# Filler matmuls on the tensor engine during the start-up weight transposes, with one new semaphore wait

A Trainium2 kernel in raw Bass, reviewed for correctness before it was run.

## The reference

~~~python
import numpy as np
import jax
import jax.numpy as jnp
def _softmax(x, axis=-1):
    return jax.nn.softmax(x, axis=axis)
def _gelu(x):
    return jax.nn.gelu(x, approximate=True)
def _silu(x):
    return jax.nn.silu(x)
def _sigmoid(x):
    return jax.nn.sigmoid(x)
def _layernorm(x, axis=-1, eps=1e-05):
    m = jnp.mean(x, axis=axis, keepdims=True)
    v = jnp.var(x, axis=axis, keepdims=True)
    return (x - m) / jnp.sqrt(v + eps)
def _scatter_add(tgt, idx, src, axis=0):
    return tgt.at[idx].add(src)
def _segment_sum(src, seg, n):
    return jax.ops.segment_sum(src, seg, n)
kernel_name = 'mk_macaron_d1_jaxref_r4_01ad4f'
def setup_inputs(seed: int=0):
    np.random.seed(seed)
    _w = jnp.asarray
    def _L0_attn_setup():
        import math
        import jax, jax.numpy as jnp
        import numpy as np
        B, S, D = (4, 512, 256)
        def _complex_proj(x, W, b):
            p = jnp.einsum('bsd,ed->bse', x, W) + b
            p = p.reshape(*x.shape[:-1], x.shape[-1], 2)
            return (p[..., 0], p[..., 1])
        key = jax.random.key(seed)
        ks = jax.random.split(key, 9)
        sd = 1.0 / math.sqrt(D)
        return {'hidden_states': jax.random.normal(ks[0], (B, S, D), jnp.float32), 'Wq': jax.random.normal(ks[1], (2 * D, D), jnp.float32) * sd, 'bq': jax.random.normal(ks[2], (2 * D,), jnp.float32) * 0.01, 'Wk': jax.random.normal(ks[3], (2 * D, D), jnp.float32) * sd, 'bk': jax.random.normal(ks[4], (2 * D,), jnp.float32) * 0.01, 'Wv': jax.random.normal(ks[5], (2 * D, D), jnp.float32) * sd, 'bv': jax.random.normal(ks[6], (2 * D,), jnp.float32) * 0.01, 'Wo': jax.random.normal(ks[7], (D, 2 * D), jnp.float32) * sd, 'bo': jax.random.normal(ks[8], (D,), jnp.float32) * 0.01}
    _L0_attn_in = _L0_attn_setup()
    def _L0_ffn_setup():
        import jax, jax.numpy as jnp
        import numpy as np
        BLOCK = 16
        _GRID = jnp.array([0.0, 0.5, 1.0, 1.5, 2.0, 3.0, 4.0, 6.0], dtype=jnp.float32)
        _MID = jnp.array([0.25, 0.75, 1.25, 1.75, 2.5, 3.5, 5.0], dtype=jnp.float32)
        def fp4_quant_dequant(x):
            shape = x.shape
            xb = x.reshape(shape[:-1] + (shape[-1] // BLOCK, BLOCK))
            scale = jnp.max(jnp.abs(xb), axis=-1, keepdims=True) / 6.0
            scale = jnp.maximum(scale, jnp.float32(1e-12))
            xn = xb / scale
            idx = jnp.searchsorted(_MID, jnp.abs(xn))
            q = _GRID[idx] * jnp.sign(xn) * scale
            return q.reshape(shape)
        def fp4_linear(x, w):
            xq = fp4_quant_dequant(x)
            wq = fp4_quant_dequant(w)
            return jnp.einsum('bsk,nk->bsn', xq, wq)
        key = jax.random.key(seed)
        k1, k2, k3, k4 = jax.random.split(key, 4)
        H, I = (256, 704)
        x = jax.random.normal(k1, (4, 1024, H), dtype=jnp.float32)
        w_gate = jax.random.normal(k2, (I, H), dtype=jnp.float32) * 0.02
        w_up = jax.random.normal(k3, (I, H), dtype=jnp.float32) * 0.02
        w_down = jax.random.normal(k4, (H, I), dtype=jnp.float32) * 0.02
        return {'x': x, 'w_gate': w_gate, 'w_up': w_up, 'w_down': w_down}
    _L0_ffn_in = _L0_ffn_setup()
    _d = {'L0_attn_hidden_states': _L0_attn_in['hidden_states'], 'L0_attn_Wq': _L0_attn_in['Wq'], 'L0_attn_bq': _L0_attn_in['bq'], 'L0_attn_Wk': _L0_attn_in['Wk'], 'L0_attn_bk': _L0_attn_in['bk'], 'L0_attn_Wv': _L0_attn_in['Wv'], 'L0_attn_bv': _L0_attn_in['bv'], 'L0_attn_Wo': _L0_attn_in['Wo'], 'L0_attn_bo': _L0_attn_in['bo'], 'L0_ffn_w_gate': _L0_ffn_in['w_gate'], 'L0_ffn_w_up': _L0_ffn_in['w_up'], 'L0_ffn_w_down': _L0_ffn_in['w_down']}
    _x0 = _d['L0_attn_hidden_states']
    _d['L0_attn_hidden_states'] = jax.random.normal(jax.random.fold_in(jax.random.key(seed), 1), (2, 2048, 256), dtype=_x0.dtype)
    del _x0
    return _d
def reference(L0_attn_hidden_states, L0_attn_Wq, L0_attn_bq, L0_attn_Wk, L0_attn_bk, L0_attn_Wv, L0_attn_bv, L0_attn_Wo, L0_attn_bo, L0_ffn_w_gate, L0_ffn_w_up, L0_ffn_w_down):
    def _L0_attn_ref(hidden_states, Wq, bq, Wk, bk, Wv, bv, Wo, bo):
        import math
        import jax, jax.numpy as jnp
        import numpy as np
        B, S, D = (4, 512, 256)
        def _complex_proj(x, W, b):
            p = jnp.einsum('bsd,ed->bse', x, W) + b
            p = p.reshape(*x.shape[:-1], x.shape[-1], 2)
            return (p[..., 0], p[..., 1])
        dim = hidden_states.shape[-1]
        qr, qi = _complex_proj(hidden_states, Wq, bq)
        kr, ki = _complex_proj(hidden_states, Wk, bk)
        vr, vi = _complex_proj(hidden_states, Wv, bv)
        scale = 1.0 / math.sqrt(dim)
        scores = (jnp.einsum('bsd,btd->bst', qr, kr) + jnp.einsum('bsd,btd->bst', qi, ki)) * scale
        w = jax.nn.softmax(scores, axis=-1)
        o_r = jnp.einsum('bst,btd->bsd', w, vr)
        o_i = jnp.einsum('bst,btd->bsd', w, vi)
        out = jnp.stack([o_r, o_i], axis=-1).reshape(*hidden_states.shape[:-1], 2 * dim)
        return jnp.einsum('bse,de->bsd', out, Wo) + bo
    def _L0_ffn_ref(x, w_gate, w_up, w_down):
        import jax, jax.numpy as jnp
        import numpy as np
        BLOCK = 16
        _GRID = jnp.array([0.0, 0.5, 1.0, 1.5, 2.0, 3.0, 4.0, 6.0], dtype=jnp.float32)
        _MID = jnp.array([0.25, 0.75, 1.25, 1.75, 2.5, 3.5, 5.0], dtype=jnp.float32)
        def fp4_quant_dequant(x):
            shape = x.shape
            xb = x.reshape(shape[:-1] + (shape[-1] // BLOCK, BLOCK))
            scale = jnp.max(jnp.abs(xb), axis=-1, keepdims=True) / 6.0
            scale = jnp.maximum(scale, jnp.float32(1e-12))
            xn = xb / scale
            idx = jnp.searchsorted(_MID, jnp.abs(xn))
            q = _GRID[idx] * jnp.sign(xn) * scale
            return q.reshape(shape)
        def fp4_linear(x, w):
            xq = fp4_quant_dequant(x)
            wq = fp4_quant_dequant(w)
            return jnp.einsum('bsk,nk->bsn', xq, wq)
        gate = fp4_linear(x, w_gate)
        y = fp4_linear(x, w_up)
        h = jax.nn.silu(gate) * y
        return fp4_linear(h, w_down)
    x = L0_attn_hidden_states
    x = x + 0.5 * _L0_ffn_ref(_layernorm(x, axis=-1), L0_ffn_w_gate, L0_ffn_w_up, L0_ffn_w_down)
    x = x + _L0_attn_ref(_layernorm(x, axis=-1), L0_attn_Wq, L0_attn_bq, L0_attn_Wk, L0_attn_bk, L0_attn_Wv, L0_attn_bv, L0_attn_Wo, L0_attn_bo)
    x = x + 0.5 * _L0_ffn_ref(_layernorm(x, axis=-1), L0_ffn_w_gate, L0_ffn_w_up, L0_ffn_w_down)
    return x
_drawn_inputs = setup_inputs
def setup_inputs(seed=0):
    import zlib
    import numpy as np
    out = dict(_drawn_inputs(seed))
    spreads = {}
    factors = {'L0_attn_bq': 35.959, 'L0_attn_bk': 64.0, 'L0_attn_bv': 3.854, 'L0_attn_bo': 5.913}
    for name, (base, spread) in spreads.items():
        noise = np.random.default_rng([zlib.crc32(name.encode()), seed]).standard_normal(out[name].shape)
        drawn = base * np.exp(spread * noise) if base else spread * noise
        out[name] = jnp.asarray(drawn.astype(out[name].dtype))
    for name, factor in factors.items():
        out[name] = (out[name] * factor).astype(out[name].dtype)
    return out
~~~

## The kernel before

This version passed the check below.

Parts that the change does not touch are left out, as marked.

~~~python
from contextlib import ExitStack
import numpy as np
import concourse.bass as bass
from concourse import mybir
F32 = mybir.dt.float32
F32R = mybir.dt.float32r
ALU = mybir.AluOpType
ACT = mybir.ActivationFunctionType
AX_X = mybir.AxisListType.X
P = 128
BLOCK = 16
SIX = 6.0
TINY = 1e-12
EPS = 1e-5
ROUND = float(2 ** 22)
INV_SIX_UP = float(np.float32(1.0 / 6.0) * np.float32(1.0 + 2.0 ** -22))
def between(c, first, last):
    return first <= c <= last if isinstance(c, int) else True
def macaron_kernel(nc, x_in, wq, bq, wk, bk, wv, bv, wo, bo, w_gate, w_up, w_down, out):
    T, D = x_in.shape
    I = w_gate.shape[0]
    E = wq.shape[0]
    B = 2
    S = T // B
    NT = T // P
    NS = S // P
    KD = D // P
    KE = E // P
    G = 2 * I
    GT = G // P
    Z = I + D
    ZB = Z // BLOCK
    HB = I // BLOCK
    HK = I // P
    HR = I - HK * P
    NG = S // 512
    QT = 4
    NQ = NT // QT
    HQ = NQ // B
    CH = NS
    VH = NS // 2
    RING = CH + 6
    LAST_ORDER = (2, 0, 1, 3)
    SCORES_ALONE = {HQ - 1: (7,), NQ - 1: (5, 9, 13)}
    PR = 4
    VW = 2 * D + 2
    ROOT = float(np.sqrt(D))
    SCALE = 1.0 / float(np.sqrt(D))
    LEAD = 4
    FREE_FROM = NT - 2 * 5
    NCH = NT + LEAD
    NW = 6
    assert HR == 64 and G == GT * P and GT * D == 4 * I and E == 4 * P and NS == 16
    ctx = ExitStack()
    with ctx:
        def sb(name, shape, dt=F32, at=ctx):
            return at.enter_context(nc.sbuf_tensor(name, shape, dt))
        def ps(name, shape):
            return ctx.enter_context(nc.psum_tensor(name, shape, F32))
        def sem(name):
            return ctx.enter_context(nc.semaphore(name))
# ... lines 62 to 65 left out
        wd_hl = sb("wd_hl", [P, HK + 1, 2 * D], F32R)
        neg_ident = sb("neg_ident", [P, P], F32R)
        m_hi = sb("m_hi", [P, KD, D], F32R)
        m_lo = sb("m_lo", [P, KD, D], F32R)
# ... lines 70 to 91 left out
        rounded = sb("rounded", [P, Z], at=ffn)
        grid = sb("grid", [P, Z], at=ffn)
        zq = sb("zq", [P, Z + HR], at=ffn)
        amax = sb("amax", [P, ZB], at=ffn)
# ... lines 96 to 144 left out
        bank5 = ps("bank5", [P, 5, 512])
        bank2 = ps("bank2", [P, 2, 512])
        bank_b = ps("bank_b", [P, 512])
        bank4 = bank5[:, 0:4, :]
        bank_a = bank5[:, 4, :]
        value_banks = (bank_a, bank_b[:])
        out_banks = (bank5[:, 3, :], bank5[:, 4, :], bank2[:, 0, :], bank_b[:])
        shift_bank = bank5[:, 2, :]
        flat5 = bank5[:].rearrange("p a n -> p (a n)")
# ... lines 154 to 156 left out
        dn_last = bank4[:, 1, 0:D]
        wabs = (flat5[:, 3 * 512:3 * 512 + I], bank2[:].rearrange("p a n -> p (a n)")[:, 0:I])
        m_bank = bank4[:, 2, :]
        woT_bank = (bank_b[:], bank2[:, 0, :])
        nv_bank = bank_b[:]
        rk_sum, bv_sum = bank4[:, 2, 0:D], bank4[:, 2, D:2 * D]
        bq_sum = bank2[:, 0, 0:1 + KD]
        bq_row = xjunk[0:1].rearrange("p a d -> p (a d)")[:, 0:D + 1]
        ident_set, ident_done, half_set, neg_set = (sem("ident_set"), sem("ident_done"), sem("half_set"),
# ... lines 166 to 169 left out
        x_in_s = [sem(f"x_in{n}") for n in range(len(x_parts))]
        wc = {k: sem("w_" + k) for k in ("amax", "up", "neg", "inv", "y", "y_pool", "abs", "rnd", "grid", "q", "T", "hi",
                                         "sub", "lo")}
        aw = {k: sem("aw_" + k) for k in ("bcast", "bk", "row", "row_s", "woT", "woT_s", "m", "m_hi", "m_sub", "m_lo", "nv", "nv_hi",
# ... lines 174 to 229 left out
        def T_bank(k):
            return bank5[:, 0:2, :] if k == NT - 2 else bank2[:]
        def early(k):
            return isinstance(k, int) and k < 0
        def yabs_of(f, k, lo, hi):
            return yabs_sb[:, lo:hi] if early(k) or f and (at(k, 0) or at(k, 1)) else yabs[:, lo:hi]
        def keys_bank(b, g):
            if b:
                return bank5[:, 0:2, :]
            return (bank5[:, 3:5, :], bank2[:], bank5[:, 2:4, :], bank2[:])[g]
        def query_bank(n, e):
            if e == 0:
                return bank5[:, 0, :]
            return bank2[:, 1, :] if n else bank5[:, 1, :]
        def top_bank(n):
            return bank2[:, 1, :] if n == HQ - 1 else bank5[:, 1, :]
        def keys_input(b, g, a):
            return xn[:, a, :] if b else xk[:, 4 * g + a, :]
# ... lines 248 to 274 left out
        Y_MADE = {0: ("y", 1), 1: ("y_pool", 1), 2: ("y_pool", 2), 3: ("y", 2), 4: ("y", 3), 5: ("y_pool", 3)}
        SCALED = (1, 2, 3, 3, 4, 4)
        groups = list(weight_groups())
        G1 = sum(n_pieces < NW for *_, n_pieces in groups)
        def group_bank(n, hi_dst):
            if n < G1:
                return (bank4[:, 0, :], bank4[:, 1, :], bank_b[:])[n % 3][:, 0:hi_dst.shape[1]]
            return (bank_b[:], bank2[:, 0, :])[(n - G1) % 2].rearrange("p (a d) -> p a d", d=D)
        def down_groups(c):
            return {-1: (G1, G1 + 1), 0: (G1 + 2,)}.get(c, ())
# ... lines 285 to 322 left out
        def _(pool):
# ... lines 324 to 366 left out
            def weight_q(i):
                c = slice(i * I, (i + 1) * I)
                pool.wait_ge(wc["neg"], SCALED[i])
                pool.wait_ge(wc["grid"], i + 1)
                last = nc.gpsimd.tensor_tensor(out=blocks(wraw[:, c]), in0=blocks(wgrid[:, i % 2, :]),
                                               in1=spread(wsm[:, 2, i * HB:(i + 1) * HB], HB), op=ALU.mult)
# ... lines 373 to 398 left out
            def ffn_step(f):
# ... lines 400 to 409 left out
                def quantised(k, par):
# ... lines 411 to 418 left out
                    for lo, hi, to in pieces:
                        nb = (hi - lo) // BLOCK
                        last = nc.gpsimd.tensor_tensor(out=blocks(zq[:, to:to + hi - lo]), in0=blocks(grid[:, lo:hi]),
                                                       in1=spread(s_neg[:, par, lo // BLOCK:hi // BLOCK], nb),
                                                       op=ALU.mult)
# ... lines 424 to 530 left out
        def _(dve):
# ... lines 532 to 549 left out
            def weight_scales(n, first, last):
                c = slice(first * HB, last * HB)
                nc.vector.tensor_reduce(out=wsm[:, 0, c], in_=blocks(wraw[:, first * I:last * I]), axis=AX_X,
                                        op=ALU.max, apply_absolute_value=True).then_inc(wc["amax"], 1)
                dve.wait_ge(wc["amax"], n)
                nc.vector.tensor_scalar(out=wsm[:, 1, c], in0=wsm[:, 0, c], scalar1=TINY * SIX, scalar2=INV_SIX_UP,
# ... lines 556 to 568 left out
            def weight_grid(i):
# ... lines 570 to 573 left out
                if i:
                    dve.wait_ge(wc["grid"], i)
                nc.vector.scalar_tensor_tensor(out=wrnd[:], in0=wabs_i, scalar=ROUND, in1=wy[:, i % 2, :],
                                               op0=ALU.max, op1=ALU.add).then_inc(wc["rnd"], 1)
# ... lines 578 to 580 left out
                nc.vector.scalar_tensor_tensor(out=wgrid[:, i % 2, :], in0=wabs_i, scalar=ROUND, in1=wrnd[:],
                                               op0=ALU.max, op1=ALU.subtract).then_inc(wc["grid"], 1)
            def row_term(t):
                if t:
# ... lines 585 to 596 left out
            def ffn_step(f):
# ... lines 598 to 602 left out
                def scales(k, par):
# ... lines 604 to 609 left out
                    nc.vector.tensor_reduce(out=amax[:, n], in_=blocks(z[:, lo:hi]), axis=AX_X, op=ALU.max,
                                            apply_absolute_value=True).then_inc(amax_done, 1)
                    dve.wait_ge(amax_done, number(f, k))
                    nc.vector.scalar_tensor_tensor(out=s_up[:, n], in0=amax[:, n], scalar=TINY * SIX,
# ... lines 614 to 622 left out
                def to_grid(k):
# ... lines 624 to 635 left out
                    if f or between(k, 1 - LEAD, NT - 1):
                        dve.wait_ge(zq_done, number(f, k) - 1)
                    nc.vector.scalar_tensor_tensor(out=grid[:, lo:hi], in0=abs_k, scalar=ROUND,
                                                   in1=rounded[:, lo:hi], op0=ALU.max,
                                                   op1=ALU.subtract).then_inc(grid_done, 1)
# ... lines 641 to 678 left out
                def lower_first(k, par):
                    dve.wait_ge(hi_done, number(f, k))
                    nc.vector.tensor_tensor(out=T_lo[:, par, 0:4, :],
                                            in0=bank2[:, 0, :].rearrange("p (n t) -> p n t", t=P),
                                            in1=T_hi[:, par, 0:4, :].bitcast(F32),
                                            op=ALU.subtract).then_inc(first_lo, 1)
# ... lines 685 to 696 left out
                def quantised_late(k, par):
                    dve.wait_ge(grid_done, number(f, k))
                    dve.wait_ge(T_done, number(f, k - 1))
                    nc.vector.tensor_tensor(out=blocks(zq[:, 0:I]), in0=blocks(grid[:, 0:I]),
                                            in1=spread(s_neg[:, par, 0:HB], HB), op=ALU.mult)
                    nc.vector.tensor_tensor(out=blocks(zq[:, I:I + HR]), in0=blocks(grid[:, I - HR:I]),
                                            in1=spread(s_neg[:, par, HB - HR // BLOCK:HB], HR // BLOCK),
                                            op=ALU.mult).then_inc(zq_done, 1)
# ... lines 705 to 970 left out
        def _(act):
            act.wait_ge(half_set, 1)
            nc.scalar.activation(warm[:], mhalf[:, 0:1], ACT.Silu)
            act.wait_ge(ident_done, 1)
            nc.scalar.activation(neg_ident[:], ident[:], ACT.Copy, scale=-1.0).then_inc(neg_set, 1)
            def upper_group(n):
                _, hi_dst, lo_dst, _ = groups[n]
                act.wait_ge(wc["T"], n + 1)
                nc.scalar.activation(hi_dst, group_bank(n, hi_dst), ACT.Copy).then_inc(wc["hi"], 1)
            def lower_group(n):
                _, hi_dst, lo_dst, _ = groups[n]
                act.wait_ge(wc["sub"], n + 1)
                nc.scalar.activation(lo_dst, group_bank(n, hi_dst), ACT.Copy).then_inc(wc["lo"], 1)
            def weight_abs(i):
                made, count = Y_MADE[i]
                act.wait_ge(wc[made], count)
                if i >= 2:
                    act.wait_ge(wc["grid"], i - 1 if i < 5 else i)
                nc.scalar.activation(wabs[i % 2 if i < 4 else 0], wy[:, i % 2, :], ACT.Abs,
                                     scale=ROUND).then_inc(wc["abs"], 1)
# ... lines 991 to 1012 left out
            def query_row():
                act.wait_ge(aw["row"], 1)
                act.wait_ge(x_var, 8)
                nc.scalar.activation(bq_row, bank2[0:1, 0, 0:D + 1], ACT.Copy).then_inc(aw["row_s"], 1)
            def query_bias():
                act.wait_ge(aw["bq"], 1)
# ... lines 1019 to 1348 left out
            p_upper(n - 1, CH - 2)
            normalise(0)
            p_upper(n - 1, CH - 1)
            exponential(n, 0)
            absolute(-4)
            p_upper(n, 0)
            normalise(1)
            for c in range(1, 4):
                exponential(n, c)
                p_upper(n, c)
            chain_upper(-4, 0)
            chain_rest(-4, 0)
            absolute(-3)
            normalise(2)
            for c in range(4, 9):
                exponential(n, c)
                p_upper(n, c)
            absolute(-2)
            normalise(3)
            exponential(n, 9)
            chain_upper(-3, 1)
            p_upper(n, 9)
            exponential(n, 10)
            exponential(n, 11)
            chain_rest(-3, 1)
            for c in range(12, CH):
                exponential(n, c)
            nc.scalar.activation(warm[:], mhalf[:, 0:1], ACT.Silu)
            silu_gate(0)
            chain_upper(-2, 0)
            absolute(-1)
            normalise(4)
            p_upper(n, 10)
            chain_rest(-2, 0)
            p_upper(n, 11)
            p_upper(n, 12)
            silu_gate(1)
            absolute(0)
            normalise(5)
            p_upper(n, 13)
            chain_upper(-1, 1)
            p_upper(n, 14)
            p_upper(n, 15)
            chain_rest(-1, 1)
            silu_gate(2)
            ffn_rounds(step2, 0)
        @block.tensor
        def _(pe):
            def transpose(dst, src):
                return nc.tensor.transpose(dst, src, ident[:])
            def transpose_to(dst, src, first):
                return nc.tensor.matmul(dst, lhsT=src, rhs=ident[:], is_transpose=True, start=first, stop=True,
                                        skip_group_check=True)
            pe.wait_ge(ident_done, 1)
            def product(dst, left, right, first=True):
                for j in range(KE):
                    last = nc.tensor.matmul(dst, lhsT=left[:, j, :], rhs=right[:, j, :],
                                            start=first and j == 0, stop=j == KE - 1, skip_group_check=True)
                return last
            def key_query_product():
                pe.wait_ge(qk_in, 16 * 2)
                product(m_bank[:, 0:D], wq_s[:, :, 0:P], wk_s[:, :, 0:D])
            def key_query_rest(j):
                last = nc.tensor.matmul(m_bank[:, D:2 * D], lhsT=wq_s[:, j, P:2 * P], rhs=wk_s[:, j, 0:D],
                                        start=False, stop=j == KE - 1, skip_group_check=True)
                if j == KE - 1:
                    last.then_inc(aw["m"], 1)
            def key_query_lower():
                pe.wait_ge(aw["m_hi"], 1)
                nc.tensor.matmul(m_bank, lhsT=neg_ident[:], rhs=m_hi[:].rearrange("p a d -> p (a d)"), start=False,
                                 stop=True, skip_group_check=True).then_inc(aw["m_sub"], 1)
            def query_row():
                pe.wait_ge(aw["bk"], 1)
                product(bank2[0:1, 0, 0:D + 1], b3[:, 0, :].unsqueeze(2),
                        wk_s[:, :, 0:D + 1]).then_inc(aw["row"], 1)
            def query_bias():
                pe.wait_ge(aw["row_s"], 1)
                one = ident[0:1, 0:1]
                cols = [bq_row[:, D:D + 1].to_broadcast([1, P])] + [bq_row[:, e * P:(e + 1) * P] for e in range(KD)]
                for n, col in enumerate(cols):
                    last = nc.tensor.matmul(bq_sum[:, n:n + 1], lhsT=col, rhs=one, start=n == 0, stop=True,
                                            skip_group_check=True)
                last.then_inc(aw["bq"], 1)
            def transpose_wo(n):
                pe.wait_ge(wo_in, 16)
                for j in (2 * n, 2 * n + 1):
                    for ft in range(KD):
                        last = transpose(woT_bank[n][:, (j % 2) * D + ft * P:(j % 2) * D + (ft + 1) * P],
                                         wo_s[:, ft, :].rearrange("f (p j) -> f j p", j=KE)[:, j, :])
                last.then_inc(aw["woT"], 1)
            def value_output_product(dt):
                if dt == 0:
                    pe.wait_ge(aw["woT_s"], 2)
                    pe.wait_ge(wv_in, 16)
                product(nv_bank[:, dt * D:(dt + 1) * D], wv_s[:, :, dt * P:(dt + 1) * P], woT,
                        dt == 0).then_inc(aw["nv"], 1)
            def value_output_lower():
                pe.wait_ge(aw["nv_hi"], 1)
                nc.tensor.matmul(nv_bank.rearrange("p (a d) -> p a d", d=D), lhsT=neg_ident[:], rhs=nv[:, :, 0:D],
                                 start=False, stop=True, skip_group_check=True).then_inc(aw["nv_sub"], 1)
            def key_bias_row():
                pe.wait_ge(aw["bcast"], 1)
                product(rk_sum, bkB, wq_s).then_inc(aw["rows"], 1)
            def value_bias_row():
                product(bv_sum, bvB, woT, False).then_inc(aw["rows"], 1)
            def weight_lower(n):
                _, hi_dst, _, _ = groups[n]
                pe.wait_ge(wc["hi"], n + 1)
                nc.tensor.matmul(group_bank(n, hi_dst), lhsT=neg_ident[:], rhs=hi_dst, start=False, stop=True,
                                 skip_group_check=True).then_inc(wc["sub"], 1)
            def transpose_group(n):
                srcs, hi_dst, _, pieces = groups[n]
                pe.wait_ge(wc["q"], pieces)
                if n < G1:
                    if n >= 3:
                        pe.wait_ge(wc["lo"], n - 2)
                elif n == G1:
                    pe.wait_ge(aw["nv_lo"], 1)
                elif n == G1 + 1:
                    pe.wait_ge(aw["bq_s"], 2)
                elif n == G1 + 2:
                    pe.wait_ge(wc["lo"], n - 1)
                to = group_bank(n, hi_dst)
                for a, src in enumerate(srcs):
                    dst = (to[:, a * P:(a + 1) * P] if n < G1 else
                           to[:, a // KD, (a % KD) * P:(a % KD + 1) * P])
                    last = transpose_to(dst, src, a == 0)
                last.then_inc(wc["T"], 1)
            pe.wait_ge(neg_set, 1)
            def gate_up(par, part):
                lo, hi = ((0, 512), (512, 1024), (1024, G))[part]
                terms = [(T, kd, w) for kd in range(KD)
                         for T, w in ((T_hi, w1_hi), (T_hi, w1_lo), (T_lo, w1_hi))]
                for n, (T, kd, w) in enumerate(terms):
                    last = nc.tensor.matmul(gu[:, lo:hi], lhsT=T[:, par, HK + kd, :], rhs=w[:, kd, lo:hi],
                                            start=n == 0, stop=n == len(terms) - 1)
                if part == 1:
                    last.then_inc(gate_done, 1)
                if part == 2:
                    last.then_inc(gu_done, 1)
            def project_down_first(par, dn):
                terms = [(k, half) for k in range(HK) for half in (0, D)]
                for n, (k, half) in enumerate(terms):
                    nc.tensor.matmul(dn, lhsT=T_hi[:, par, k, :], rhs=wd_hl[:, k, half:half + D],
                                     start=n == 0, stop=False)
            def project_down_rest(par, dn):
                terms = [(T_hi, HK + KD, HK, half) for half in (0, D)] + [(T_lo, k, k, 0) for k in range(HK)]
                for n, (T, k, wk, half) in enumerate(terms):
                    last = nc.tensor.matmul(dn, lhsT=T[:, par, k, :], rhs=wd_hl[:, wk, half:half + D],
                                            start=False, stop=n == len(terms) - 1)
                last.then_inc(dn_done, 1)
            def transpose_chain(f, c):
                pe.wait_ge(zq_done, number(f, c))
                x_cols = [(HK + kd, Z + HR - D + kd * P) for kd in range(KD)]
                cols = x_cols
                if hidden(c):
                    cols = [(n, n * P) for n in range(HK)] + ([] if late(c) else x_cols) + [(HK + KD, HK * P)]
                for m, (n, col) in enumerate(cols):
                    last = transpose_to(T_bank(c)[:, n // 4, (n % 4) * P:(n % 4 + 1) * P],
                                        zq[:, col:col + P], m == 0 or n == 4)
                last.then_inc(T_done, 1)
            def chain_lower(f, c, par):
                pe.wait_ge(hi_done, number(f, c))
                if hidden(c):
                    for bank in range(1 if by_vector(f, c) else 0, 2):
                        last = nc.tensor.matmul(bank2[:, bank, :], lhsT=neg_ident[:],
                                                rhs=T_hi[:, par, 4 * bank:4 * bank + 4, :],
                                                start=False, stop=True, skip_group_check=True)
                else:
                    last = nc.tensor.matmul(bank2[:, 1, P:3 * P], lhsT=neg_ident[:],
                                            rhs=T_hi[:, par, HK:HK + KD, :],
                                            start=False, stop=True, skip_group_check=True)
                last.then_inc(sub_done, 1)
            def ffn_step(f):
                def step(c, par):
                    gated = c + 3 < NT
                    extra = f == 0
                    pe.wait_ge(lo_done, number_lo(f, c) - 1)
                    if extra and c == -1:
                        query_bias()
                        value_output_lower()
                    if gated:
                        pe.wait_ge(gu_read, NT * f + c + 3)
                        gate_up(1 - par, 0)
                    if gated and c < 0:
                        gate_up(1 - par, 1)
                        gate_up(1 - par, 2)
                    if extra and c == 0:
                        transpose_group(G1 + 2)
                        pe.wait_ge(wc["lo"], G1 + 2)
                    if by_vector(f, c - 1):
                        pe.wait_ge(first_lo, vector_lowers(f, c - 1))
                    if f and c == 0:
                        pe.wait_ge(x_att, NT - QT + 1)
                    transpose_chain(f, c)
                    if extra and c == -2:
                        pe.wait_ge(aw["woT_s"], 2)
                        query_row()
                        value_output_product(0)
                    if extra and c == -1:
                        transpose_group(G1)
                    if extra and c == 0:
                        weight_lower(G1 + 2)
                    if gated and c >= 0:
                        gate_up(1 - par, 1)
                    if extra and c == NT - 3:
                        pe.wait_ge(gu_read, NT)
                        key_bias_row()
                    chain_lower(f, c, par)
                    if extra and c == -2:
                        value_output_product(1)
                    if extra and c == -1:
                        transpose_group(G1 + 1)
                        weight_lower(G1)
                        weight_lower(G1 + 1)
                    if gated and c >= 0:
                        gate_up(1 - par, 2)
                    if hidden(c):
                        if f and c == 0:
                            pe.wait_ge(x_att, NT)
                        if f or c:
                            pe.wait_ge(down_done, (NT - 1) * f + c)
                        else:
                            pe.wait_ge(wc["lo"], len(groups))
                        project_down_first(par, dn)
                        pe.wait_ge(lo_done, number_lo(f, c))
                        if by_vector(f, c):
                            pe.wait_ge(first_lo, vector_lowers(f, c))
                        project_down_rest(par, dn)
                def last_two():
                    pe.wait_ge(gu_read, NT * (f + 1))
                    transpose_chain(f, NT - 2)
                    if f == 0:
                        transpose_keys(0, 0)
                    down_late(0, dn)
                    transpose_chain(f, NT - 1)
                    down_late_rest(0, dn)
                    down_late(1, dn_last)
                    down_late_rest(1, dn_last)
                def down_late(par, dn):
                    pe.wait_ge(late_hi, 2 * f + par + 1)
                    if par == 0:
                        pe.wait_ge(down_done, (NT - 1) * f + NT - 2)
                    for k in range(HK):
                        if k == 4:
                            pe.wait_ge(hi_done, number(f, NT - 2 + par))
                        for half in (0, D):
                            nc.tensor.matmul(dn, lhsT=T_hi[:, par, k, :], rhs=wd_hl[:, k, half:half + D],
                                             start=k == 0 and half == 0, stop=False)
                def down_late_rest(par, dn):
                    terms = [(T_lo, k, k, 0) for k in range(HK)] + [(T_hi, HK + KD, HK, half) for half in (0, D)]
                    for n, (T, k, wk, half) in enumerate(terms):
                        if n in (0, 4):
                            pe.wait_ge(late_lo, 4 * f + 2 * par + 1 + n // 4)
                        last = nc.tensor.matmul(dn, lhsT=T[:, par, k, :], rhs=wd_hl[:, wk, half:half + D],
                                                start=False, stop=n == len(terms) - 1)
                    last.then_inc(dn_done, 1)
                return step, last_two
            def transpose_keys(b, g):
                if b:
                    pe.wait_ge(xk2_done, 4 * (g + 1))
                else:
                    pe.wait_ge(xk_done, 4 * (g + 1))
                to = keys_bank(b, g)
                for kd in range(KD):
                    for a in range(4):
                        last = transpose(to[:, kd, a * P:(a + 1) * P], keys_input(b, g, a)[:, kd * P:(kd + 1) * P])
                last.then_inc(kT_done, 1)
            def rounds(f, first):
                step, last_two = ffn_step(f)
                for c in range(first, NT - 2):
                    step(c, c % 2)
                last_two()
            key_query_product()
            key_query_rest(0)
            transpose_group(0)
            transpose_group(1)
            key_query_rest(1)
            weight_lower(0)
            weight_lower(1)
            key_query_rest(2)
            transpose_group(2)
            transpose_group(3)
            key_query_rest(3)
            weight_lower(2)
            weight_lower(3)
            key_query_lower()
            transpose_group(4)
            transpose_group(5)
            transpose_chain(0, -4)
            weight_lower(4)
            weight_lower(5)
            chain_lower(0, -4, 0)
            pe.wait_ge(wc["lo"], G1)
            pe.wait_ge(lo_done, number_lo(0, -4))
            gate_up(0, 0)
            gate_up(0, 1)
            pe.wait_ge(aw["m_lo"], 1)
            gate_up(0, 2)
            transpose_chain(0, -3)
            transpose_wo(0)
            chain_lower(0, -3, 1)
            transpose_wo(1)
            rounds(0, -2)
            def queries(n):
                b, g = n // HQ, n % HQ
                pe.wait_ge(klo_done, b * NG + g + 1)
                if n == HQ:
                    pe.wait_ge(m_done, HQ)
                elif n:
                    pe.wait_ge(top_done, tops(n - 1, CH - 2))
                cols = slice(g * QT * P, (g + 1) * QT * P)
                terms = [(m, kk, kd) for kd in range(KD)
                         for m, kk in ((m_hi, k_hi), (m_hi, k_lo), (m_lo, k_hi))]
                for e in range(KD):
                    if n == 0 and e == 1:
                        pe.wait_ge(x_last, 1)
                    for i, (m, kk, kd) in enumerate(terms):
                        last = nc.tensor.matmul(query_bank(n, e), lhsT=m[:, kd, e * P:(e + 1) * P],
                                                rhs=kk[:, kd, cols], start=i == 0, stop=i == len(terms) - 1)
                    last.then_inc(q_done, 1)
            def values(b, h):
                pe.wait_ge(klo_done, b * NG + h // 2 + 1)
                if h >= 2:
                    pe.wait_ge(vlo_done, VH * b + h - 1)
                elif b:
                    pe.wait_ge(x_att, NS)
                elif h:
                    pe.wait_ge(down_done, NT - 1)
                for a in range(2):
                    t = slice((2 * h + a) * P, (2 * h + a + 1) * P)
                    terms = [(kk, kd, half) for kd in range(KD)
                             for kk, half in ((k_hi, 0), (k_hi, D), (k_lo, 0))]
                    for i, (kk, kd, half) in enumerate(terms):
                        last = nc.tensor.matmul(value_bank(h)[:, a, :], lhsT=kk[:, kd, t],
                                                rhs=nv[:, kd, half:half + D], start=i == 0 and a == 0,
                                                stop=i == len(terms) - 1, skip_group_check=True)
                last.then_inc(v_done, 1)
            def scores(n, c):
                pe.wait_ge(qlo_done, KD * (n + 1))
                pe.wait_ge(klo_done, NG + NG if n >= HQ else c // 4 + 1)
                if c == 1 and n and n != HQ:
                    pe.wait_ge(m_done, n)
                if c >= 2:
                    pe.wait_ge(evac_done, CH * n + c - 1)
                if c >= 3:
                    pe.wait_ge(top_done, tops(n, c - 2))
                t = slice(c * P, (c + 1) * P)
                terms = [(kk, q, kd) for kd in range(KD)
                         for kk, q in ((k_hi, q_hi), (k_hi, q_lo), (k_lo, q_hi))]
                for i, (kk, q, kd) in enumerate(terms):
                    last = nc.tensor.matmul(score_bank(c), lhsT=kk[:, kd, t], rhs=q[:, kd, :],
                                            start=i == 0, stop=i == len(terms) - 1)
                last.then_inc(s_done, 1)
            def transpose_top(n):
                pe.wait_ge(top_done, tops(n, CH - 1))
                for a in range(QT):
                    last = transpose_to(top_bank(n)[:, a * P:(a + 1) * P], top[:, a * P:(a + 1) * P], a == 0)
                last.then_inc(topT_done, 1)
            def spread_shift(n):
                pe.wait_ge(sh_done, n + 1)
                if n:
                    pe.wait_ge(diff_done, CH * n)
                else:
                    pe.wait_ge(klo_done, NG)
                for a in range(QT):
                    last = transpose_to(shift_bank[:, a * P:(a + 1) * P],
                                        shift[:, a:a + 1].to_broadcast([P, P]), a == 0)
                last.then_inc(spread_done, 1)
            def weighted_values(n, c):
                g = CH * n + c
                pe.wait_ge(plo_done, g + 1)
                if c == 0 and n % HQ == 0:
                    pe.wait_ge(vlo_done, VH * (n // HQ + 1))
                    if n == 0:
                        pe.wait_ge(ones_set, 1)
                ends = n == NQ - 1 and c == CH - 1
                for a in LAST_ORDER if ends else range(QT):
                    if c == 0 and n:
                        pe.wait_ge(x_att, QT * (n - 1) + a + 1)
                    q = slice(a * P, (a + 1) * P)
                    o = out_banks[a]
                    hi, lo = upper_buf(n, c), lower_buf(n, c)
                    nc.tensor.matmul(o[:, 0:D + 2], lhsT=hi[:, q], rhs=v_hl[:, c, 0:D + 2],
                                     start=c == 0, stop=False, skip_group_check=True)
                    nc.tensor.matmul(o[:, 0:D], lhsT=hi[:, q], rhs=v_hl[:, c, D + 2:],
                                     start=False, stop=False, skip_group_check=True)
                    last = nc.tensor.matmul(o[:, 0:D + 2], lhsT=lo[:, q], rhs=v_hl[:, c, 0:D + 2],
                                            start=False, stop=c == CH - 1, skip_group_check=True)
                    if ends and a == LAST_ORDER[0]:
                        last.then_inc(pv_first, 1)
                last.then_inc(pv_done, 1)
            queries(0)
            transpose_keys(0, 1)
            value_bias_row()
            values(0, 0)
            values(0, 1)
            pe.wait_ge(aw["rows_s"], 2)
            transpose_keys(0, 2)
            values(0, 2)
            scores(0, 0)
            pe.wait_ge(klo_done, 2)
            transpose_keys(0, 3)
            scores(0, 1)
# ... lines 1753 to 1860 left out
_INS = ['L0_attn_hidden_states', 'L0_attn_Wq', 'L0_attn_bq', 'L0_attn_Wk', 'L0_attn_bk', 'L0_attn_Wv',
        'L0_attn_bv', 'L0_attn_Wo', 'L0_attn_bo', 'L0_ffn_w_gate', 'L0_ffn_w_up', 'L0_ffn_w_down']
def kernel(**inputs):
# ... lines 1864 to 1867 left out
    for name in _INS:
# ... lines 1869 to 1872 left out
        args.append(nc.dram_tensor(f"in_{name}", a.shape, mybir.dt.from_np(a.dtype), kind="ExternalInput").ap())
    out = nc.dram_tensor("out_0", arrays[f"in_{_INS[0]}"].shape, F32, kind="ExternalOutput").ap()
# ... lines 1875 to 1878 left out
~~~

## The change

The tensor engine falls idle twice in the start-up phase while the weights are quantised and transposed, and an idle PE array drops to its half-rate clock. A helper `keep_running(n)` issues n matmuls on operands that are already resident and writes the product to a PSUM bank that is free at that point, where nothing reads it. Seven run before `weight_lower(2)`, behind a wait on the fourth quantised weight piece that frees the bank. Two more run after the first activation chain, so that `gate_up` starts on a warm array.

~~~diff
--- before.py
+++ after.py
@@ -1455,8 +1455,11 @@
                 _, hi_dst, _, _ = groups[n]
                 pe.wait_ge(wc["hi"], n + 1)
                 nc.tensor.matmul(group_bank(n, hi_dst), lhsT=neg_ident[:], rhs=hi_dst, start=False, stop=True,
                                  skip_group_check=True).then_inc(wc["sub"], 1)
+            def keep_running(n):
+                for _ in range(n):
+                    nc.tensor.matmul(bank2[:, 0, :], lhsT=neg_ident[:], rhs=groups[0][1], start=True, stop=True)
             def transpose_group(n):
                 srcs, hi_dst, _, pieces = groups[n]
                 pe.wait_ge(wc["q"], pieces)
                 if n < G1:
@@ -1629,8 +1632,10 @@
             key_query_rest(2)
             transpose_group(2)
             transpose_group(3)
             key_query_rest(3)
+            pe.wait_ge(wc["grid"], 4)
+            keep_running(7)
             weight_lower(2)
             weight_lower(3)
             key_query_lower()
             transpose_group(4)
@@ -1638,8 +1643,9 @@
             transpose_chain(0, -4)
             weight_lower(4)
             weight_lower(5)
             chain_lower(0, -4, 0)
+            keep_running(2)
             pe.wait_ge(wc["lo"], G1)
             pe.wait_ge(lo_done, number_lo(0, -4))
             gate_up(0, 0)
             gate_up(0, 1)
~~~

## The check

The check is the build for the chip, then a run in the instruction-level simulator with its race detector on. The run must end, and the outputs must be finite and agree with the reference within bounds. The ways it can end:

A. it passes
B. a data race: two accesses to the same memory (SBUF, PSUM or DRAM) that nothing orders, a PSUM bank conflict among them
C. a semaphore race: a wait that different increments can meet, or an increment or clear that is not ordered with a wait and can change what the wait sees
D. deadlock or hang: instructions wait on each other for ever, whether the build finds the cycle, the simulator stops, or the run times out
E. NaN or inf turns up in an output or on the way
F. wrong values: finite, but they differ from the reference by more than the check allows
G. a read of memory that was never written or still holds another tile's data, or an access out of bounds
H. the build refuses the kernel: no space, an operand or instruction that the hardware rules do not allow, or a check of the builder such as low-precision accumulation
I. the chip stops the program with an error

## The review, before the run

**Target bank, first call.** The fillers write `bank2[:, 0, :]`. Its early non-PE user is `wabs[1]`, `bank2` columns 0 to 703, so all of bank 0 and 192 columns of bank 1. ACT writes it in `weight_abs` with index `i % 2 if i < 4 else 0`, so only for pieces 1 and 3; pieces 4 and 5 go to `wabs[0]` in banks 3 and 4 of `bank5`. DVE reads it twice in `weight_grid`, and the second read carries `.then_inc(wc["grid"], 1)`. A count of 4 therefore means that piece 3 has been read for the last time, and ACT's write precedes that read. `pe.wait_ge(wc["grid"], 4)` orders the fillers after both. No race or bank conflict found.

**Later users of bank 0.** `woT_bank[1]`, `query_row`, `bq_sum`, group `G1 + 1` and the hidden chains are written first by PE, later in the same queue. The explicit openings use `start=True` (`first and j == 0`, `n == 0`, `a == 0`, `m == 0 or n == 4`), so bits and data left by a filler do not enter a sum. `transpose_wo` uses plain transposes, which accumulate nothing.

**Second call.** It follows `chain_lower(0, -4, 0)`. Chunk -4 has only x columns, n = 5 and 6, so `n // 4` is 1 and its data lie in `bank2[:, 1, P:3 * P]`. ACT's remaining copy of that chunk reads bank 1 while the fillers write bank 0. The Trainium skill's PSUM page makes different banks safe for concurrent engines, and a `first_mm` write clears bits only in its own 2 KiB bank. The pending chunk is not disturbed.

**Operands.** `neg_ident` is covered by `pe.wait_ge(neg_set, 1)`. `groups[0][1]` is written by `upper_group(0)`, and PE has passed `wc["hi"] >= 1` in `weight_lower(0)`. The same pair already feeds `weight_lower(0)`, so the dtypes are accepted.

**Shape.** The output is 512 wide, so group 0 must be 512 wide too, and its definition is not shown. Six groups over two `kd` halves and `GT` = 11 tiles, at most four tiles to a bank, suggest 4, 4 and 3 tiles. These need 2, 3 and 4 pieces (1024, 2048 and 2816 columns over 704), all below `NW`, so `G1` = 6. The first is then 512. A narrower first group would be refused at build.

**Accumulation groups.** Each filler opens and closes its own group, and no group is open in bank 0 at either point. Leaving out `skip_group_check` is harmless, as in `gate_up`.

**Semaphore counts.** `wc["grid"]` rises once per piece, six in all, from DVE in order. PE is one more reader of a monotonic count.

**Deadlock, the least trusted place.** PE now needs grid 4 before `weight_lower(2)`, `weight_lower(3)` and `key_query_lower`. Before the change it needed grid 4 by `transpose_group(4)` at the latest, through `wc["q"]` 4 and Pool's `pool.wait_ge(wc["grid"], i + 1)`. A cycle arises if ACT places `lower_group(2)`, or the copy behind `m_sub`, ahead of `weight_abs(3)`, or if DVE waits on one of these before `weight_grid(3)`.

`weight_abs(3)` itself needs only grid 2 and `("y", 2)`. `transpose_group(2)` already needs q 3, hence grid 3, so `upper_group(2)` cannot run before grid 3 and `lower_group(2)` is later still. Delaying `weight_abs(3)` past it would idle DVE in the middle of the weight pipeline. The exact ACT and DVE order is not shown, so some risk stays.

**Numerics.** No value that is read later changes.

Chances: A 87%, B 4%, C 1%, D 4%, E 0.5%, F 1%, G 0.5%, H 2%, I 0%.

Forecast: A.

## The result

The version passed the check. It also gave the right result on a Trainium2 chip.

## An earlier try

An earlier version of this change failed with a data race:

~~~text
PsumBankConflict: PSUM bank conflict (core 0): PE WRITE(bank2) and the earlier DVE READ(bank2) both use PSUM bank 5, partitions 0-31, and nothing orders them: the earlier instruction is DVE instruction #24 and engine PE is only synchronized with DVE instructions through #22. Two engines may not access one 2048-byte PSUM bank within the same 32-partition quadrant at the same time, reads included and whether or not their bytes overlap (here partitions 0-127 on DVE and 0-127 on PE): the bank is one single-ported RAM per partition and the hardware does not arbitrate. On trn2 the NEFF runs to completion and NRT reports TRAINIUM_NC_ERROR_TYPE_PSUM_COLLISION (NRT_EXEC_COMPLETED_WITH_ERR, code 1004), a colliding read can return corrupted data and a colliding Activation or DVE write is mostly dropped; measured for every pairing of a PE write, an Activation read or write and a DVE read or write in one block, clean across quadrants and across banks. Order the two with a semaphore wait, or put them on different banks. (neuron-cc's scheduler fences such pairs, in a pass concourse does not run; Tile serializes the accesses to each PSUM bank.)
[cut]
~~~

From that version to this one:

~~~diff
--- before.py
+++ after.py
@@ -1627,18 +1627,19 @@
             transpose_group(0)
             transpose_group(1)
             key_query_rest(1)
             weight_lower(0)
             weight_lower(1)
             key_query_rest(2)
             transpose_group(2)
             transpose_group(3)
             key_query_rest(3)
+            pe.wait_ge(wc["grid"], 4)
             keep_running(7)
             weight_lower(2)
             weight_lower(3)
             key_query_lower()
             transpose_group(4)
             transpose_group(5)
             transpose_chain(0, -4)
             weight_lower(4)
             weight_lower(5)
~~~

## Which parts matter

Each of these was run through the same check:

- the change without its part at lines 1633 to 1633 (from `weight_lower(2)`) of the kernel before: passed the check
- the change without its part at lines 1642 to 1642 (from `pe.wait_ge(wc["lo"], G1)`) of the kernel before: passed the check

## Why

**The first call and `wabs[1]`.** The fillers write `bank2[:, 0, :]`. Before that, the bank belongs to `wabs[1]`: ACT writes it in `weight_abs` for pieces 1 and 3, by `wabs[i % 2 if i < 4 else 0]`. DVE reads it twice per piece in `weight_grid`, and the second read carries `.then_inc(wc["grid"], 1)`. Piece 3 is the last piece to use this buffer, so grid 4 marks the last DVE read. ACT's write of piece 3 precedes that read.

`pe.wait_ge(wc["grid"], 4)` puts PE behind all of this. The earlier try decides the point. Without that line the check stopped with a PSUM bank conflict, a PE write against an earlier DVE read, both in PSUM bank 5 of `bank2`. `bank5` has five banks and is declared first, so PSUM bank 5 fits `bank2[:, 0, :]`.

The report says PE was "only synchronized with DVE instructions through #22", while the read was #24. That fits PE's waits before the fillers. The last one for a quantised piece is `pe.wait_ge(wc["q"], pieces)` in `transpose_group(3)`. By the tile count this needs three pieces, so it reaches DVE's work through Pool only as far as piece 2. The wait after it in that function, `pe.wait_ge(wc["lo"], n - 2)`, is met by ACT's `lower_group(0)`, and by the report it carried PE no further than #22 either. The numbering of DVE instructions is not shown, so which of the two reads #24 is stays open.

A wait of 3 in place of 4 would leave the reads of piece 3 unordered in the same way (not run).

**The second call.** The run without the first part, and so without the added wait and the seven fillers, still passed. The two later fillers therefore do not need the new wait. By the tile count, `transpose_group(4)` waits for four quantised pieces, and Pool's `pool.wait_ge(wc["grid"], i + 1)` carries grid 4 to PE through that count. `transpose_group(4)` stands earlier in PE's order than `keep_running(2)`.

While these two fillers run, chunk -4 is still being finished. It lies in `bank2[:, 1, P:3 * P]`, a different bank. The Trainium skill, under "PSUM — Partial Sum Buffer", confines what a group's opening matmul clears to the bank it writes. A filler aimed at bank 1 with `start=True` would have been unordered with ACT's remaining copy of that chunk and could have overwritten it (not run).

**Values left in the bank.** Nothing reads the product. The PE users that follow are later in the same queue, and those that accumulate open with `start=True`, for example `n == 0` in `query_bias` and `a == 0` in `transpose_group`. Stale data and written-bits therefore do not reach a sum. A later user that counted on a cleared bank would have broken here.

**Operands.** PE has passed `pe.wait_ge(neg_set, 1)`, and `weight_lower(0)` has waited for `wc["hi"]` and used the same `neg_ident` and `groups[0][1]`.

**Deadlock.** In PE's order the new wait stands before `weight_lower(2)`, ahead of the place where grid 4 was first needed. The holder is DVE's `weight_grid(3)`, which follows ACT's `weight_abs(3)`. The conditions visible in `weight_abs(3)` are `("y", 2)` and grid 2, neither of which comes from PE. The run ended, so no cycle exists.

**Not settled.** The run without the second part passed as well, so neither part is needed for correctness. No run shown measures time, so whether the fillers keep the array warm is open.

## On a chip

The chip gave the right result, so correctness is not in doubt for that run; what remains open is the purpose of the fillers, since no timing is shown. The Trainium skill, under "TensorE: Matmul & The Clock Gate", says that the array's clock follows its activity in a free-running window, so the effect may vary from run to run. A passing simulator check says nothing of that.

## The review in hindsight

The forecast was right. The step that decided it was the ownership count for `wabs[1]`: "A count of 4 therefore means that piece 3 has been read for the last time, and ACT's write precedes that read." With the sentence after it, this names the ordering that the earlier try lacked and the line that supplies it.

The review's tile count, by which group 3 needs only three pieces, also helps to explain why the wait is necessary for the seven fillers. Without it PE has followed DVE's work only through piece 2, which fits the report. The review named deadlock as the place of least trust, because the ACT and DVE order is left out. That was a fair remainder, and the completed run closes it. No real flaw appears.

## What to carry to other kernels

A matmul whose result is thrown away is still a write to a PSUM bank. Before adding one, list every earlier reader and writer of that bank on other engines, views under other names included, and find the wait that puts the new write behind the last of them. A wait that covers an earlier piece does not cover the next one, as the earlier try here showed. Check also that no accumulation is open in the bank, that the next user on any engine is ordered behind the new write (these fillers increment no semaphore), and that the next accumulating user opens its group with a clearing first matmul.
